# A change to a kernel

A Trainium2 kernel in raw Bass. Each change is traced through the code before it is run; then its result is given, and at the end why.

## The inputs

From the reference program:

~~~python
kernel_name = 'mk_adj_preln_d2_adj_r2_d8d229'
~~~

The reference program's inputs, by name, type and shape:

~~~text
x: float32 [3327, 256]
adj: float32 [3327, 3327]
L0_gnn_W: float32 [256, 256]
L0_gnn_b: float32 [256]
L1_gnn_W1: float32 [256, 64]
L1_gnn_W2: float32 [64, 64]
L1_gnn_W3: float32 [256, 64]
L1_gnn_U1: float32 [2, 256, 256]
L1_gnn_U2: float32 [2, 256, 256]
L1_gnn_U3: float32 [2, 256, 256]
L1_gnn_gamma: float32 [256]
L1_gnn_beta: float32 [256]
~~~

## The kernel

This version passes the check below. Parts that the changes do not touch are left out, as marked.

~~~python
import math
import numpy as np
import concourse.bass as bass
from concourse import mybir
class Idx:
    def __init__(self, g, off, base=0, unroll=2):
        self.g, self.off, self.base, self.unroll = g, off, base, unroll
        self.static = isinstance(g, int)
        self.t = unroll * g + off
        self.n = unroll * g + (off + base)
        self.slot = off % 2
        self.third = off % 3
        self.use = unroll // 2 * g + (off + base) // 2
        self.use_here = unroll // 2 * g + off // 2
    def __add__(self, d):
        return Idx(self.g, self.off + d, self.base, self.unroll)
    def inside(self, tiles):
        return not self.static or 0 <= self.t < tiles
    def ring(self, per, c):
        s = per * (self.off + self.base) + c
        return s % 2, per * (self.unroll // 2) * self.g + s // 2
def gnn_program(nc, x, adj, W, b, W1, W2, W3, U1, U2, U3, gamma, beta, out):
    f32, f16, i32 = mybir.dt.float32, mybir.dt.float16, mybir.dt.int32
    ALU, ACT, AX = mybir.AluOpType, mybir.ActivationFunctionType, mybir.AxisListType
    P = 128
    N, D = x.shape
    DA = W2.shape[0]
    KD = D // P
    T = -(-N // P)
    NP = T * P
    LAST = N - (T - 1) * P
    EPS = 1e-5
    SCALE = 1024.0
    NUCLEUS = 0.9
    CW = 512
    LCH = [(c, min(CW, N - c)) for c in range(0, N, CW)]
    TCH = [(c, min(7, T - c)) for c in range(0, T, 7)]
    HCH = [(c, min(8, T - c)) for c in range(0, T, 8)]
    NL, NT, NH = len(LCH), len(TCH), len(HCH)
# ... lines 40 to 74 left out
    q_d = nc.dram_tensor("q_d", [2, T, DA, P], f32, kind="Internal").ap()
    x1_d = nc.dram_tensor("x1_d", [P, T * D], f32, kind="Internal").ap()
    y_d = nc.dram_tensor("y_d", [T, P, D], f32, kind="Internal").ap()
# ... lines 78 to 82 left out
    def sem(name):
        if name not in sem_names:
            sem_names[name] = nc.alloc_semaphore(name)
        return sem_names[name]
    def sem2(name):
        return [sem(f"{name}_{u}") for u in range(2)]
    region = sb("region", [P, T * 2 * D], f32)
    xa = sb("xa", [P, T, D], f32)
    keys = sb("keys", [P, NP], f32)
# ... lines 92 to 95 left out
    junk_v = sb("junk_v", [P, NP], f16)
    junk_a = sb("junk_a", [P, NP], f16)
    fb_sb = sb("fb_sb", [P, 4 * D], f16)
    pt = [sb(f"pt{u}", [P, 7 * P], f32) for u in range(2)]
    parts = region[:, 0:T * D].bitcast(f16).rearrange("p (t c) -> p t c", c=2 * D)
    yall = region[:, 0:T * D].rearrange("p (t d) -> p t d", d=D)
# ... lines 102 to 104 left out
    x_all = pb_all[:, 0:T * D].rearrange("p (t d) -> p t d", d=D)
    ident = sb("ident", [P, P], f32)
    ident16 = sb("ident16", [P, P], f16)
    padone = sb("padone", [P, 1], f32)
    early = below[:, :]
    w_sb = early[:, 0:KD * D].rearrange("p (k d) -> p k d", d=D)
    b_bc = early[:, KD * D:(KD + 1) * D]
    e0 = (KD + 1) * D
# ... lines 113 to 118 stand in the diff
    w3_sb = sb("w3_sb", [P, KD, DA], f32)
    u_sb = sb("u_sb", [P, 3, KD, D], f32)
    stats = sb("stats", [P, T, 6], f32)
    mv = sb("mv", [P, T, 2], f32)
    ve = sb("ve", [P, T], f32)
    sd = sb("sd", [P, T], f32)
    lt = sb("lt", [P, T], f32)
    ly = sb("ly", [P, T, 1], f32)
    lb = sb("lb", [P, T, 1], f32)
# ... lines 128 to 138 left out
    t256 = [sb(f"t256_{u}", [P, 2, D], f32) for u in range(2)]
    xf_sb = [sb(f"xf_sb{u}", [P, D], f32) for u in range(2)]
    xb_sb = [sb(f"xb_sb{u}", [P, D], f32) for u in range(2)]
    xo_sb = [sb(f"xo_sb{u}", [P, D], f32) for u in range(2)]
    xk_sb = sb("xk_sb", [P, D], f32)
    zt = sb("zt", [P, 6, P], f32)
    y_sb = [sb(f"y_sb{u}", [P, D], f32) for u in range(2)]
    qs = [sb(f"qs{u}", [P, P], f32) for u in range(2)]
# ... lines 147 to 188 left out
    ones_r, cand, rest, same, rank, top, run, taken, edges_r, full, peaks = (small[:, a:a + w] for a, w in zip(starts, widths))
    pairs = [nc.alloc_psum_tensor(f"banks{2 * i}", [P, 2 * CW], f32) for i in range(4)]
    bank = [pairs[i // 2][:, i % 2 * CW:(i % 2 + 1) * CW] for i in range(8)]
# ... lines 192 to 194 left out
    class Chain:
        def __init__(self, eng, name, base=0):
            self.eng, self.sem, self.base, self.count = eng, sem(name), base, 0
        def link(self, ins, hold=False):
            self.count += 1
            ins.then_inc(self.sem, 1)
            self.eng.wait_ge(self.sem, self.base + self.count)
            if hold:
                nc.vector.memset(tick[:, 0:1], 0.0)
        def add(self, ins):
            self.count += 1
            ins.then_inc(self.sem, 1)
        def wait(self):
            self.eng.wait_ge(self.sem, self.base + self.count)
# ... lines 209 to 229 stand in the diff
        with eng.Fori(0, groups) as g:
            for u in range(unroll):
# ... lines 232 to 241 stand in the diff
    with nc.Block() as block:
        @block.sync
        def _(sp):
            sp.wait_ge(sem("x_pad_clear"), 1)
            sp.dma_start(x_all[:, 0:XH, :], x[0:XH * P, :].rearrange("(t p) d -> p t d", p=P)).then_inc(sem("x_loaded"), 16)
            sp.dma_start(x_all[:, XH:T - 1, :], x[XH * P:(T - 1) * P, :].rearrange("(t p) d -> p t d", p=P)).then_inc(sem("x_loaded"), 16)
            even = LAST - LAST % 16
            for r0, r1 in ((0, even), (even, LAST)):
                if r1 > r0:
                    sp.dma_start(x_all[r0:r1, T - 1, :], x[(T - 1) * P + r0:(T - 1) * P + r1, :]).then_inc(sem("x_loaded"), 16)
            sp.dma_start(w_sb[:, :, :], W.rearrange("(k p) n -> p k n", p=P)).then_inc(sem("w_loaded"), 16)
            sp.dma_start(b_bc, bc(b)).then_inc(sem("w_loaded"), 16)
            sp.dma_start(w1_sb[:, :, :], W1.rearrange("(k p) n -> p k n", p=P)).then_inc(sem("w_loaded"), 16)
            sp.dma_start(w3_sb[:, :, :], W3.rearrange("(k p) n -> p k n", p=P)).then_inc(sem("w_loaded"), 16)
            sp.dma_start(w2_sb, W2).then_inc(sem("w_loaded"), 16)
# ... lines 257 to 263 stand in the diff
                                sp.dma_start(adj_in[j.slot][r0:r1, 0:N], adj[(T - 1) * P + r0:(T - 1) * P + r1, :])\
                                    .then_inc(sem("adj_last_loaded"), 16)
                    else:
                        sp.dma_start(adj_in[j.slot][:, 0:N], adj_t[dyn(j)]).then_inc(sem2("adj_loaded")[j.slot], 16)
                if i.inside(T):
                    sp.wait_ge(sem2("at_ready")[i.slot], NH * (i.use + 1))
# ... lines 270 to 275 stand in the diff
        @block.gpsimd
        def _(pool):
            nc.gpsimd.memset(ident[:, :], 0.0).then_inc(sem("const_chain"), 1)
            nc.gpsimd.memset(padone[:, :], 1.0).then_inc(sem("const_chain"), 1)
            for u in range(2):
                nc.gpsimd.memset(adj_in[u][:, N:NP], 0.0).then_inc(sem("adj_pad"), 1)
            pool.wait_ge(sem("const_chain"), 2)
            nc.gpsimd.affine_select(out=ident[:, :], in_=ident[:, :], compare_op=ALU.not_equal, fill=1.0, base=0,
                                    pattern=[[-1, P]], channel_multiplier=1).then_inc(sem("const_chain"), 1)
            nc.gpsimd.affine_select(out=padone[:, :], in_=padone[:, :], compare_op=ALU.is_ge, fill=0.0, base=-LAST,
# ... lines 286 to 307 stand in the diff
            nc.scalar.activation(wq_sb[:, :, :].rearrange("p k c -> p (k c)"), bank[5][:, 0:KD * DA], ACT.Copy).then_inc(sem("wq"), 1)
            act.wait_ge(sem("adj_pad"), 2)
            def body(i):
                j = i + 2
                if j.inside(T):
                    if j.static and j.t == T - 1:
# ... lines 314 to 324 stand in the diff
                    nc.scalar.activation(zt[:, 0:KD, :], bank[4][:, 0:KD * P].rearrange("p (k c) -> p k c", c=P), ACT.Copy,
                                         scale=1.0 / SCALE).then_inc(sem("aggT"), 1)
                if i.inside(T):
                    act.wait_ge(sem2("agg_psum")[i.slot], i.use + 1)
# ... lines 329 to 338 stand in the diff
            dve.wait_ge(sem("x_loaded"), 16 * (3 + (1 if LAST % 16 and LAST > 16 else 0)))
            with dve.Fori(0, T // 4) as g:
                for u in range(4):
                    nc.vector.bn_stats(stats[:, 4 * g + u, :], x_all[:, 4 * g + u, :]).then_inc(sem("ln_stats"), 1)
            for t in range(T // 4 * 4, T):
                nc.vector.bn_stats(stats[:, t, :], x_all[:, t, :]).then_inc(sem("ln_stats"), 1)
            dve.wait_ge(sem("ln_stats"), 1 * T)
            for t in range(T):
                nc.vector.bn_aggr(mv[:, t, :], stats[:, t, :]).then_inc(sem("ln_mv"), 1)
            dve.wait_ge(sem("ln_mv"), 1 * T)
            layernorm_scalars(dve, 0, SCALE)
            dve.wait_ge(sem("w_loaded"), 16 * 5)
# ... lines 351 to 357 stand in the diff
                        dve.wait_ge(sem2("tr_psum")[s], use + 1)
# ... lines 359 to 366 stand in the diff
                    dve.wait_ge(sem("cs_tmp"), j.n + 1)
                    nc.vector.tensor_tensor(colsum[:, :], colsum[:, :], cs_tmp[:, :], ALU.add).then_inc(sem("colsum"), 1)
                if i.inside(T):
                    dve.wait_ge(sem2("agg_lo")[i.slot], i.use + 1)
                    dve.wait_ge(sem2("agg_used")[i.slot], i.use)
                    nc.vector.tensor_tensor(xf_sb[i.slot][:, :], bank[2 + i.slot][:, 0:D], t256[i.slot][:, 0, :], ALU.add)\
                        .then_inc(sem2("agg_sum")[i.slot], 1)
                k = i + -1
                if k.inside(T):
# ... lines 376 to 383 stand in the diff
            pe.wait_ge(sem("consts"), 2)
            pe.wait_ge(sem("const_chain"), 3)
            for k in range(KD):
                last = nc.tensor.transpose(bank[4][0:DA, k * P:(k + 1) * P], w1_sb[:, k, :], ident[:, :])
            last.then_inc(sem("w1t_psum"), 1)
            pe.wait_ge(sem("w1t"), 1)
            for k in range(KD):
# ... lines 391 to 426 stand in the diff
                    pe.wait_ge(sem("hw_done"), k.n)
# ... lines 428 to 433 stand in the diff
        def _(sp):
            sp.wait_ge(sem("x1"), T)
# ... lines 436 to 447 stand in the diff
        def _(dve):
            ch = Chain(dve, "mid_chain")
            ch.link(nc.vector.tensor_tensor(colsum[:, T - 1:T], colsum[:, T - 1:T], padone[:, :], ALU.add))
            ch.link(nc.vector.reciprocal(rdeg[:, :, 0], colsum[:, :]))
            ch.link(nc.vector.tensor_scalar(lt[:, :], colsum[:, :], 1.0, 1e-12, ALU.add, ALU.max))
            ch.link(nc.vector.reciprocal(cinv[:, :, 0], lt[:, :]))
            ch.link(nc.vector.tensor_scalar(lt[:, :], rowsum[:, :, 0], 1.0, 1e-12, ALU.add, ALU.max))
# ... lines 455 to 471 left out
            with dve.Fori(0, T // 4) as g:
                for u in range(4):
                    nc.vector.bn_stats(stats[:, 4 * g + u, :], x_all[:, 4 * g + u, :]).then_inc(sem("ln_stats"), 1)
            for t in range(T // 4 * 4, T):
                nc.vector.bn_stats(stats[:, t, :], x_all[:, t, :]).then_inc(sem("ln_stats"), 1)
            dve.wait_ge(sem("ln_stats"), 2 * T)
            for t in range(T):
# ... lines 479 to 535 stand in the diff
        AB, EARLY, SUB = ACT_BISECTIONS[s], EARLY_BISECTIONS[s], ROUGH[s]
        G, R = SEGMENTS[s], SORTED[s]
        def S(name):
            return sem(f"step_{name}")
        def S2(name):
            return sem2(f"step_{name}")
        def step_sweep(eng, body):
            sweep(eng, -2, 3, (T - 8) // 6, T + 2, body, base=s * T, unroll=6)
        def after(eng, name, i, per=1, more=0):
            if not i.static or i.n > 0:
                eng.wait_ge(S(name), per * i.n + more)
        with nc.Block() as block:
            @block.sync
            def _(sp):
                def body(i):
# ... lines 551 to 567 left out
                    if not first and i.inside(T):
                        sp.wait_ge(S2("y_stored")[i.slot], 16 * i.use)
                        sp.dma_start(y_sb[i.slot][:, :], y_d[dyn(i)]).then_inc(S2("y_loaded")[i.slot], 16)
                    if first and k.inside(T):
                        sp.wait_ge(S2("xo")[k.slot], k.use + 1)
                        sp.dma_start(xa_d[dyn(k)], xo_sb[k.slot][:, :]).then_inc(S2("xo_stored")[k.slot], 16)
                        sp.wait_ge(S2("fb_lo")[k.slot], 2 * (k.use + 1))
# ... lines 575 to 591 stand in the diff
                    for v in pb:
                        nc.gpsimd.memset(v[:, N:NP], 0.0).then_inc(S("p_pad"), 1)
                def body(i):
                    j, k = i + 1, i + -1
                    if j.inside(T):
                        pool.wait_ge(S2("at_loaded")[j.slot], 16 * (j.use + 1))
                        nc.gpsimd.tensor_tensor(at[j.slot][:, j.t, :], at[j.slot][:, j.t, :], ident16[:, :], ALU.add)\
                            .then_inc(S2("st_ready")[j.slot], 1)
                    if first and k.inside(T):
                        pool.wait_ge(S2("fb_hi")[k.slot], 3 * (k.use + 1))
                        nc.gpsimd.tensor_tensor(fb_sb[:, D:2 * D], xf_sb[k.slot][:, :], fb_sb[:, 0:D], ALU.subtract)\
                            .then_inc(S2("fb_lo")[k.slot], 1)
# ... lines 604 to 609 stand in the diff
                def bisect(j, n):
                    u = j.third
                    p, o, ln = pb[u][:, 0:N], over[u], log_t[u]
                    ch = Chain(act, "step_bisect", base=ACT_LINKS[s] * j.t + ACT_LINKS[0] * T * s)
                    ch.count = HALVES[s][n]
# ... lines 615 to 653 left out
                def body(i):
# ... lines 655 to 657 left out
                    def finish(n):
                        if j.inside(T):
                            for q in late[:n]:
                                bisect(j, q)
                        del late[:n]
# ... lines 663 to 694 left out
                    if k.inside(T):
                        act.wait_ge(S("fbT_psum"), k.n + 1)
                        act.wait_ge(S("z_psum"), k.n)
                        nc.scalar.activation(zt[:, 0:4, :].rearrange("p k c -> p (k c)"), bank[7][:, :], ACT.Copy,
                                             scale=(1.0 / SCALE if first else 1.0)).then_inc(S("fbT"), 1)
# ... lines 700 to 712 left out
                    if first and k.inside(T):
# ... lines 714 to 716 left out
                        nc.scalar.activation(fb[:, 0:D], xf_sb[k.slot][:, :], ACT.Copy).then_inc(S2("fb_hi")[k.slot], 1)
                        act.wait_ge(S2("fb_lo")[1 - k.slot], 2 * (k + 1).use)
                        nc.scalar.activation(xk_sb[:, :], xb_sb[k.slot][:, :], ACT.Copy, scale=kappa[:, :]).then_inc(S2("fb_hi")[k.slot], 1)
# ... lines 720 to 726 stand in the diff
                W8 = (N + 1) // G
                aim = AIM[s]
                if first:
# ... lines 730 to 741 left out
                    last = nc.vector.memset(below[:, N:N + 8], 0.0)
# ... lines 743 to 890 left out
                        nc.vector.tensor_tensor(y_sb[k.slot][:, :], bank[7][:, 0:D], xa[:, k.t, :], ALU.add).then_inc(S2("y_done")[k.slot], 1)
# ... lines 892 to 913 left out
                def settle(i, ch):
                    p, d = pb[i.third][:, 0:N], below[:, 0:N]
                    with dve.If(look(i, 1) > 0):
# ... lines 917 to 931 left out
                        c2.link(nc.vector.tensor_tensor(p, p, d, ALU.subtract), hold=True)
                        assert c2.count == 4, c2.count
                    with dve.Else():
                        ch.wait()
                        dve.sem_inc(S("any_un"), 1)
                        dve.sem_inc(S("settle_1"), 4)
# ... lines 938 to 943 stand in the diff
                        dve.wait_ge(S2("xo")[i.slot], i.use)
                        nc.vector.reciprocal(rkept[i.slot][:, :], run9[:, 0:1]).then_inc(S("masked"), 1)
                    else:
# ... lines 947 to 953 stand in the diff
                    pe.wait_ge(S2("q_loaded")[j.slot], 16 * (j.use + 1))
                    before, k = j + -1, j + -3
                    for c, (c0, w) in enumerate(LCH):
                        if c >= 4:
                            pe.wait_ge(S("logits_free"), NL * j.n + c - 3)
                        else:
                            if before.inside(T):
                                pe.wait_ge(S("logits_free"), NL * before.n + (5, 6, 7, 4)[c])
                            if k.inside(T):
                                sl, use = k.ring(NT, NT - 2 + c // 2)
# ... lines 964 to 966 left out
                def body(i):
# ... lines 968 to 1019 left out
                    if i.inside(T):
# ... lines 1021 to 1024 left out
                        for n in range(1 if first else 2):
                            for t in range(T):
                                mov = parts[:, t, :] if first else parts_fb[:, t, n * 2 * D:(n + 1) * 2 * D]
                                last = nc.tensor.matmul(bank[5 + n][:, :], at[i.slot][:, t, :], mov, start=(t == 0), stop=(t == T - 1))
                        last.then_inc(S("sx_psum"), 1)
                    if k.inside(T):
                        pe.wait_ge(S("fbT"), k.n + 1)
                        pe.wait_ge(S("xoT"), k.n + 1)
                        for q in range(6):
                            last = nc.tensor.matmul(bank[7][:, 0:D], zt[:, q, :], u_sb[:, q // KD, q % KD, :],
                                                    start=(q == 0), stop=(q == 5))
                        if first:
                            for n, w in enumerate((wq_sb, w3_sb)):
                                for c in range(KD):
                                    last = nc.tensor.matmul(bank[7][0:DA, D + n * P:D + (n + 1) * P], w[:, c, :], zt[:, 4 + c, :],
                                                            start=(c == 0), stop=(c == KD - 1))
                        last.then_inc(S("z_psum"), 1)
# ... lines 1042 to 1100 stand in the diff
    import numpy as _np
    import concourse.bacc as _bacc
# ... lines 1103 to 1114 left out
~~~

## The check

Each version is built for the chip and then run in the instruction-level simulator with its race detector on. The run must end, and the outputs must be finite and agree with the reference within bounds. A version can fail by a data race, a semaphore race, a deadlock, NaN or inf, wrong values, a read of memory that it has not written, or a refusal by the build. The simulator fills memory that was never written with NaN and refuses most reads of bytes that still belong to an earlier tile. The race detector takes semaphore waits and drains, with what follows from them, as order. Queue order serves between TensorE's matmuls and transposes, except in the row-tile case below; on another engine it does not order a compute instruction's write after an earlier compute instruction's read, whatever the distance. It also counts as data races, when nothing orders them, two engines on one PSUM bank and 32-partition quadrant, reads included; two matmuls from different row tiles of one tiling mode into one bank and quadrant; and two Pool instructions in which different Q7 cores both read or both write the same 16 partitions, the cores being counted from each operand's start partition. A wait on an engine's compute instruction covers its earlier compute instructions. Most reads of SBUF or PSUM bytes last written under another tensor's name are refused, padding included.

## Change 1, to the kernel above

~~~diff
--- before.py
+++ after.py
@@ -113,6 +113,10 @@
     w1_sb = early[:, e0:e0 + KD * DA].rearrange("p (k d) -> p k d", d=DA)
     w1t_sb = early[0:DA, e0 + KD * DA:e0 + KD * (DA + P)].rearrange("p (k d) -> p k d", d=P)
     w2_sb = early[0:DA, e0 + KD * (DA + P):e0 + KD * (DA + P) + DA]
+    GROUPS = [(t, min(4, T - t)) for t in range(0, T, 4)]
+    q4 = [early[0:DA, (4 + u) * CW:(5 + u) * CW] for u in range(2)]
+    xT = [v[:, :].bitcast(f32)[:, 0:KD * CW].rearrange("p (k c) -> p k c", c=CW) for v in (junk_v, junk_a)]
+    x1_in = region[:, T * D:2 * T * D].rearrange("p (t d) -> p t d", d=D)
     gamma_bc = keys[:, 0:D]
     beta_bc = keys[:, D:2 * D]
     wq_sb = sb("wq_sb", [P, KD, DA], f32)
@@ -209,21 +213,26 @@
         def all_done(self):
             self.eng.wait_ge(self.sem, self.base + self.count)
             nc.vector.memset(tick[:, 0:1], 0.0)
+    def inverse_deviation(dve, call, name, base, scale, t0, t1):
+        ch = Chain(dve, name, base=base)
+        ts = slice(t0, t1)
+        ch.link(nc.vector.tensor_scalar(ve[:, ts], mv[:, ts, 1], EPS, None, ALU.add))
+        dve.sem_inc(sem("ln_var"), 1)
+        dve.wait_ge(sem("ln_sqrt"), call + 1)
+        ch.link(nc.vector.reciprocal(sd[:, ts], sd[:, ts]))
+        ch.link(nc.vector.tensor_tensor(lt[:, ts], sd[:, ts], sd[:, ts], ALU.mult))
+        ch.link(nc.vector.tensor_tensor(lt[:, ts], lt[:, ts], ve[:, ts], ALU.mult))
+        ch.link(nc.vector.tensor_scalar(lt[:, ts], lt[:, ts], -0.5 * scale, 1.5 * scale, ALU.mult, ALU.add))
+        ch.link(nc.vector.tensor_tensor(ly[:, ts, 0], sd[:, ts], lt[:, ts], ALU.mult))
+        return ch
     def layernorm_scalars(dve, call, scale):
-        ch = Chain(dve, "ln_chain", base=7 * call)
-        ch.link(nc.vector.tensor_scalar(ve[:, :], mv[:, :, 1], EPS, None, ALU.add))
-        ch.eng.sem_inc(sem("ln_var"), 1)
-        dve.wait_ge(sem("ln_sqrt"), call + 1)
-        ch.link(nc.vector.reciprocal(sd[:, :], sd[:, :]))
-        ch.link(nc.vector.tensor_tensor(lt[:, :], sd[:, :], sd[:, :], ALU.mult))
-        ch.link(nc.vector.tensor_tensor(lt[:, :], lt[:, :], ve[:, :], ALU.mult))
-        ch.link(nc.vector.tensor_scalar(lt[:, :], lt[:, :], -0.5 * scale, 1.5 * scale, ALU.mult, ALU.add))
-        ch.link(nc.vector.tensor_tensor(ly[:, :, 0], sd[:, :], lt[:, :], ALU.mult))
+        ch = inverse_deviation(dve, call, "ln_chain", 7 * call, scale, 0, T)
         ch.link(nc.vector.tensor_tensor(lt[:, :], mv[:, :, 0], ly[:, :, 0], ALU.mult))
+        assert ch.count == 7
         nc.vector.tensor_scalar(lb[:, :, 0], lt[:, :], -1.0, None, ALU.mult).then_inc(sem("ln_ready"), 1)
-    def layernorm_sqrt(act, call):
+    def layernorm_sqrt(act, call, t0=0, t1=T):
         act.wait_ge(sem("ln_var"), call + 1)
-        nc.scalar.activation(sd[:, :], ve[:, :], ACT.Sqrt).then_inc(sem("ln_sqrt"), 1)
+        nc.scalar.activation(sd[:, t0:t1], ve[:, t0:t1], ACT.Sqrt).then_inc(sem("ln_sqrt"), 1)
     def sweep(eng, first, loop_from, groups, last, body, base=0, unroll=2):
         for i in range(first, loop_from):
             body(Idx(0, i, base, unroll))
@@ -232,10 +241,16 @@
                 body(Idx(g, loop_from + u, base, unroll))
         for i in range(loop_from + unroll * groups, last):
             body(Idx(0, i, base, unroll))
+    OUT_GROUPS = [(t, 6) for t in range(0, T - 2, 6)]
     def dyn(i):
         return i.t
+    def adj_ahead(body):
+        for i in (-2, -1):
+            body(Idx(0, i))
     def adj_sweep(eng, body):
-        sweep(eng, -2, 3, (T - 6) // 2, T + 1, body)
+        sweep(eng, 0, 3, (T - 6) // 2, T + 1, body)
+    DVE_SPLIT = [t for t in range(T) if t % 5 in (1, 3)]
+    ACT_SPLIT = [t for t in range(T) if t not in DVE_SPLIT]
     def bc(v):
         return v.partition_broadcast(P)
     XH = T // 2
@@ -257,7 +272,7 @@
             def body(i):
                 j = i + 2
                 if j.inside(T):
-                    sp.wait_ge(sem2("adj_in_free")[j.slot], j.use)
+                    sp.wait_ge(sem2("adj16_ready")[j.slot], j.use)
                     if j.static and j.t == T - 1:
                         for r0, r1 in ((0, even), (even, LAST)):
                             if r1 > r0:
@@ -270,6 +285,7 @@
                     sp.dma_start(adjT_d[dyn(i)], at[i.slot][:, :, :].rearrange("p t c -> p (t c)"))\
                         .then_inc(sem2("at_stored")[i.slot], 16)
             adj_t = adj[0:(T - 1) * P, :].rearrange("(t p) n -> t p n", p=P)
+            adj_ahead(body)
             adj_sweep(sp, body)
             for u in range(2):
                 sp.wait_ge(sem2("at_stored")[u], 16 * (T // 2))
@@ -286,22 +302,12 @@
                                     pattern=[[0, 1]], channel_multiplier=1).then_inc(sem("consts"), 1)
             pool.wait_ge(sem("const_chain"), 3)
             nc.gpsimd.tensor_copy(ident16[:, :], ident[:, :]).then_inc(sem("consts"), 1)
-            def low(i):
-                pool.wait_ge(sem2("norm_hi")[i.slot], i.use + 1)
-                nc.gpsimd.tensor_tensor(parts[:, i.t, D:2 * D], xo_sb[i.slot][:, :], parts[:, i.t, 0:D], ALU.subtract)\
-                    .then_inc(sem2("norm_lo")[i.slot], 1)
-            sweep(pool, 0, 2, T // 2 - 1, T, low)
+            for q, t in enumerate(ACT_SPLIT):
+                pool.wait_ge(sem("split_hi"), q + 1)
+                nc.gpsimd.tensor_tensor(parts[:, t, D:2 * D], xo_sb[q % 2][:, :], parts[:, t, 0:D], ALU.subtract)\
+                    .then_inc(sem("split_lo"), 1)
         @block.scalar
         def _(act):
-            layernorm_sqrt(act, 0)
-            act.wait_ge(sem("ln_ready"), 1)
-            def split(i):
-                act.wait_ge(sem2("norm_lo")[i.slot], i.use)
-                nc.scalar.activation(xo_sb[i.slot][:, :], x_all[:, i.t, :], ACT.Relu, bias=lb[:, i.t, :], scale=ly[:, i.t, :])\
-                    .then_inc(sem2("normed")[i.slot], 1)
-                act.wait_ge(sem2("normed")[i.slot], i.use + 1)
-                nc.scalar.activation(parts[:, i.t, 0:D], xo_sb[i.slot][:, :], ACT.Copy).then_inc(sem2("norm_hi")[i.slot], 1)
-            sweep(act, 0, 2, T // 2 - 1, T, split)
             act.wait_ge(sem("w1t_psum"), 1)
             nc.scalar.activation(w1t_sb[:, :, :].rearrange("p k c -> p (k c)"), bank[4][0:DA, 0:KD * P], ACT.Copy).then_inc(sem("w1t"), 1)
             act.wait_ge(sem("wq_psum"), 1)
@@ -314,11 +320,11 @@
                         act.wait_ge(sem("adj_last_loaded"), 16 * (2 if LAST % 16 and LAST > 16 else 1))
                     else:
                         act.wait_ge(sem2("adj_loaded")[j.slot], 16 * (j.use + 1))
-                    act.wait_ge(sem2("adj16_free")[j.slot], j.use)
+                    if i.inside(T):
+                        sl, use = i.ring(NH, NH - 1)
+                        act.wait_ge(sem2("tr_psum")[sl], use + 1)
                     nc.scalar.activation(adj16[j.slot], adj_in[j.slot], ACT.Copy, accum_out=rowsum[:, j.t, :])\
                         .then_inc(sem2("adj16_ready")[j.slot], 1)
-                    act.wait_ge(sem2("adj16_ready")[j.slot], j.use + 1)
-                    act.sem_inc(sem2("adj_in_free")[j.slot], 1)
                 k = i + -1
                 if k.inside(T):
                     act.wait_ge(sem("aggT_psum"), k.n + 1)
@@ -329,10 +335,19 @@
                     act.wait_ge(sem2("agg_sum")[i.slot], i.use)
                     nc.scalar.activation(t256[i.slot][:, 0, :], bank[2 + i.slot][:, D:2 * D], ACT.Copy)\
                         .then_inc(sem2("agg_lo")[i.slot], 1)
+            adj_ahead(body)
+            layernorm_sqrt(act, 0)
+            act.wait_ge(sem("ln_ready"), 1)
+            for q, t in enumerate(ACT_SPLIT):
+                if q >= 2:
+                    act.wait_ge(sem("split_lo"), q - 1)
+                nc.scalar.activation(xo_sb[q % 2][:, :], x_all[:, t, :], ACT.Relu, bias=lb[:, t, :], scale=ly[:, t, :])\
+                    .then_inc(sem("split_normed"), 1)
+                act.wait_ge(sem("split_normed"), q + 1)
+                nc.scalar.activation(parts[:, t, 0:D], xo_sb[q % 2][:, :], ACT.Copy).then_inc(sem("split_hi"), 1)
             adj_sweep(act, body)
         @block.vector
         def _(dve):
-            ch = Chain(dve, "x_stats_chain")
             half = LAST - LAST % 32
             nc.vector.memset(x_all[half:P, T - 1, :], 0.0).then_inc(sem("x_pad_clear"), 1)
             nc.vector.memset(colsum[:, :], 0.0).then_inc(sem("colsum"), 1)
@@ -351,7 +366,7 @@
             def body(i):
                 j = i + 1
                 if j.inside(T):
-                    dve.wait_ge(sem2("at_used")[j.slot], j.use)
+                    dve.wait_ge(sem2("agg_psum")[j.slot], j.use)
                     dve.wait_ge(sem2("at_stored")[j.slot], 16 * j.use)
                     for c, (t0, n) in enumerate(HCH):
                         s, use = j.ring(NH, c)
@@ -359,8 +374,7 @@
                         nc.vector.tensor_copy(at[j.slot][:, t0:t0 + n, :],
                                               bank16(s)[:, 0:n * P].rearrange("p (t c) -> p t c", c=P))\
                             .then_inc(sem2("at_ready")[j.slot], 1)
-                        dve.wait_ge(sem2("at_ready")[j.slot], NH * j.use + c + 1)
-                        dve.sem_inc(sem2("tr_free")[s], 1)
+                    dve.wait_ge(sem2("at_ready")[j.slot], NH * (j.use + 1))
                     cols = LAST if (j.static and j.t == T - 1) else P
                     dve.wait_ge(sem("colsum"), j.n + 1)
                     nc.vector.tensor_reduce(cs_tmp[:, :], at[j.slot][:, :, 0:cols], AX.X, ALU.add).then_inc(sem("cs_tmp"), 1)
@@ -376,8 +390,21 @@
                     dve.wait_ge(sem("hw_psum"), k.n + 1)
                     nc.vector.scalar_tensor_tensor(out=xa[:, k.t, :], in0=b_bc, scalar=rowsum[:, k.t, :],
                                                    in1=bank[5][:, 0:D], op0=ALU.mult, op1=ALU.add).then_inc(sem("hw_done"), 1)
+            adj_ahead(body)
+            ch = Chain(dve, "split_chain")
+            for q in range(0, len(DVE_SPLIT), 2):
+                two = [(u, DVE_SPLIT[q + u]) for u in range(2) if q + u < len(DVE_SPLIT)]
+                for u, t in two:
+                    ch.add(nc.vector.tensor_scalar(xf_sb[u][:, :], x_all[:, t, :], ly[:, t, :], lb[:, t, :], ALU.mult, ALU.add))
+                ch.wait()
+                for u, t in two:
+                    ch.add(nc.vector.tensor_scalar(parts[:, t, 0:D], xf_sb[u][:, :], 0.0, None, ALU.max))
+                ch.wait()
+                for u, t in two:
+                    nc.vector.scalar_tensor_tensor(out=parts[:, t, D:2 * D], in0=xf_sb[u][:, :], scalar=0.0, in1=parts[:, t, 0:D],
+                                                   op0=ALU.max, op1=ALU.subtract).then_inc(sem("split_lo_v"), 1)
+                dve.wait_ge(sem("split_lo_v"), q + len(two))
             adj_sweep(dve, body)
-            _ = ch
         @block.tensor
         def _(pe):
             pe.wait_ge(sem("w_loaded"), 16 * 5)
@@ -391,36 +418,34 @@
                 last = nc.tensor.matmul(bank[5][:, k * DA:(k + 1) * DA], w1t_sb[:, k, :], w2_sb, start=True, stop=True)
             last.then_inc(sem("wq_psum"), 1)
             pe.wait_ge(sem("wq"), 1)
-            for u in range(2):
-                pe.wait_ge(sem2("norm_lo")[u], T // 2)
             def body(i):
                 j, k = i + 1, i + -1
                 if j.inside(T):
                     pe.wait_ge(sem2("adj16_ready")[j.slot], j.use + 1)
                     for c, (t0, n) in enumerate(HCH):
                         s, use = j.ring(NH, c)
-                        pe.wait_ge(sem2("tr_free")[s], use)
+                        before, n0 = (j, c - 1) if c >= 2 else (j + -1, NH - 1 + c)
+                        if before.inside(T):
+                            pe.wait_ge(sem2("at_ready")[before.slot], NH * before.use + n0)
                         for t in range(n):
                             last = nc.tensor.transpose(bank16(s)[:, t * P:(t + 1) * P],
                                                        adj16[j.slot][:, (t0 + t) * P:(t0 + t + 1) * P], ident16[:, :])
                         last.then_inc(sem2("tr_psum")[s], 1)
-                        if c == NH - 1:
-                            pe.wait_ge(sem2("tr_psum")[s], use + 1)
-                            pe.sem_inc(sem2("adj16_free")[j.slot], 1)
                 if k.inside(T):
                     pe.wait_ge(sem2("agg_sum")[k.slot], k.use + 1)
                     for c in range(KD):
                         last = nc.tensor.transpose(bank[4][:, c * P:(c + 1) * P], xf_sb[k.slot][:, c * P:(c + 1) * P], ident[:, :])
                     last.then_inc(sem("aggT_psum"), 1)
                 if i.inside(T):
+                    if i.static and i.t == 0:
+                        pe.wait_ge(sem("split_lo"), len(ACT_SPLIT))
+                        pe.wait_ge(sem("split_lo_v"), len(DVE_SPLIT))
                     pe.wait_ge(sem2("at_ready")[i.slot], NH * (i.use + 1))
                     pe.wait_ge(sem2("agg_sum")[i.slot], i.use)
                     for t in range(T):
                         last = nc.tensor.matmul(bank[2 + i.slot][:, :], at[i.slot][:, t, :], parts[:, t, :],
                                                 start=(t == 0), stop=(t == T - 1))
                     last.then_inc(sem2("agg_psum")[i.slot], 1)
-                    pe.wait_ge(sem2("agg_psum")[i.slot], i.use + 1)
-                    pe.sem_inc(sem2("at_used")[i.slot], 1)
                 if k.inside(T):
                     pe.wait_ge(sem("aggT"), k.n + 1)
                     pe.sem_inc(sem2("agg_used")[k.slot], 1)
@@ -428,6 +453,7 @@
                     for c in range(KD):
                         last = nc.tensor.matmul(bank[5][:, 0:D], zt[:, c, :], w_sb[:, c, :], start=(c == 0), stop=(c == KD - 1))
                     last.then_inc(sem("hw_psum"), 1)
+            adj_ahead(body)
             adj_sweep(pe, body)
     with nc.Block() as block:
         @block.sync
@@ -436,12 +462,12 @@
             sp.dma_start(x1_d, x_all[:, :, :].rearrange("p t d -> p (t d)")).then_inc(sem("x1_stored"), 16)
             for n, u in enumerate((U1, U2, U3)):
                 sp.dma_start(u_sb[:, n, :, :], u[0].rearrange("(k p) n -> p k n", p=P)).then_inc(sem("u_loaded"), 16)
-            def body(i):
-                sp.wait_ge(sem2("q_out")[i.slot], i.use + 1)
-                sp.dma_start(q_d[0, dyn(i)], qs[i.slot][0:DA, :]).then_inc(sem2("q_stored")[i.slot], 16)
-            sweep(sp, 0, 2, T // 2 - 1, T, body)
+            for g, (t0, n) in enumerate(GROUPS):
+                sp.wait_ge(sem("q_out"), g + 1)
+                sp.dma_start(q_d[0, t0:t0 + n].rearrange("t d p -> d t p"), q4[g % 2][:, 0:n * P].rearrange("d (t p) -> d t p", p=P))\
+                    .then_inc(sem2("q_stored")[g % 2], 16)
             for u in range(2):
-                sp.wait_ge(sem2("q_stored")[u], 16 * (T // 2))
+                sp.wait_ge(sem2("q_stored")[u], 16 * ((len(GROUPS) + 1 - u) // 2))
             sp.wait_ge(sem("x1_stored"), 16)
             sp.wait_ge(sem("u_loaded"), 48)
         @block.vector
@@ -479,57 +505,65 @@
                 nc.vector.bn_aggr(mv[:, t, :], stats[:, t, :]).then_inc(sem("ln_mv"), 1)
             dve.wait_ge(sem("ln_mv"), 2 * T)
             layernorm_scalars(dve, 1, 1.0)
-            def body(i):
-                dve.wait_ge(sem2("norm_hi")[i.slot], i.use + 1 + T // 2)
-                nc.vector.scalar_tensor_tensor(out=parts[:, i.t, D:2 * D], in0=xo_sb[i.slot][:, :], scalar=SCALE,
-                                               in1=parts[:, i.t, 0:D], op0=ALU.mult, op1=ALU.subtract)\
-                    .then_inc(sem2("norm_lo")[i.slot], 1)
-                dve.wait_ge(sem2("qk_psum")[i.slot], i.use + 1)
-                dve.wait_ge(sem2("q_stored")[i.slot], 16 * i.use)
-                nc.vector.tensor_copy(qs[i.slot][0:DA, :], bank[2 + i.slot][0:DA, 0:P]).then_inc(sem2("q_out")[i.slot], 1)
-                nc.vector.tensor_copy(keys[0:DA, bass.ds(i.t * P, P)], bank[2 + i.slot][0:DA, P:2 * P])\
-                    .then_inc(sem2("qk_done")[i.slot], 1)
-            sweep(dve, 0, 2, T // 2 - 1, T, body)
+            for g, (t0, n) in enumerate(GROUPS):
+                for t in range(t0, t0 + n):
+                    dve.wait_ge(sem("hi_done"), t + 1)
+                    nc.vector.scalar_tensor_tensor(out=parts[:, t, D:2 * D], in0=xa[:, t, :], scalar=SCALE,
+                                                   in1=parts[:, t, 0:D], op0=ALU.mult, op1=ALU.subtract).then_inc(sem("lo_done"), 1)
+                dve.wait_ge(sem("qk_psum"), g + 1)
+                if g >= 2:
+                    dve.wait_ge(sem2("q_stored")[g % 2], 16 * (g // 2))
+                nc.vector.tensor_copy(q4[g % 2][:, 0:n * P], bank[4 + 2 * (g % 2)][0:DA, 0:n * P]).then_inc(sem("q_out"), 1)
+                nc.vector.tensor_copy(keys[0:DA, t0 * P:(t0 + n) * P], bank[5 + 2 * (g % 2)][0:DA, 0:n * P]).then_inc(sem("k_out"), 1)
         @block.gpsimd
         def _(pool):
             pool.wait_ge(sem("ratio"), 1)
             nc.gpsimd.partition_all_reduce(ratio_all[:, :], ratio[:, :], P, bass.bass_isa.ReduceOp.max).then_inc(sem("ratio_all"), 1)
-            def body(i):
-                pool.wait_ge(sem2("normed")[i.slot], i.use + 1 + T // 2)
-                nc.gpsimd.tensor_copy(xa[:, i.t, :], xo_sb[i.slot][:, :]).then_inc(sem2("xa_copied")[i.slot], 1)
-            sweep(pool, 0, 2, T // 2 - 1, T, body)
+            for t in range(T):
+                pool.wait_ge(sem("xa_done"), t + 1)
+                nc.gpsimd.tensor_scalar(parts[:, t, 0:D], xa[:, t, :], SCALE, None, ALU.mult).then_inc(sem("hi_done"), 1)
         @block.scalar
         def _(act):
             layernorm_sqrt(act, 1)
             act.wait_ge(sem("ln_ready"), 2)
-            def body(i):
-                act.wait_ge(sem2("xa_copied")[i.slot], i.use)
-                act.wait_ge(sem2("norm_lo")[i.slot], i.use + T // 2)
-                act.wait_ge(sem2("XT_psum")[i.slot], i.use)
-                nc.scalar.activation(xo_sb[i.slot][:, :], x_all[:, i.t, :], ACT.Relu, bias=lb[:, i.t, :], scale=ly[:, i.t, :])\
-                    .then_inc(sem2("normed")[i.slot], 1)
-                act.wait_ge(sem2("normed")[i.slot], i.use + 1 + T // 2)
-                nc.scalar.activation(parts[:, i.t, 0:D], xo_sb[i.slot][:, :], ACT.Copy, scale=SCALE).then_inc(sem2("norm_hi")[i.slot], 1)
-                act.wait_ge(sem2("XT_psum")[i.slot], i.use + 1)
-                act.wait_ge(sem2("qk_psum")[i.slot], i.use)
-                nc.scalar.activation(t256[i.slot][:, 0, :], bank[i.slot][:, 0:D], ACT.Copy).then_inc(sem2("XT")[i.slot], 1)
-            sweep(act, 0, 2, T // 2 - 1, T, body)
+            def turned(g):
+                n = GROUPS[g][1] * P
+                act.wait_ge(sem("XT_psum"), g + 1)
+                if g >= 2:
+                    act.wait_ge(sem("qk_psum"), g - 1)
+                for c in range(KD):
+                    nc.scalar.activation(xT[g % 2][:, c, 0:n], bank[2 * (g % 2) + c][:, 0:n], ACT.Copy).then_inc(sem("XT"), 1)
+            for g, (t0, n) in enumerate(GROUPS):
+                for t in range(t0, t0 + n):
+                    nc.scalar.activation(xa[:, t, :], x_all[:, t, :], ACT.Relu, bias=lb[:, t, :], scale=ly[:, t, :])\
+                        .then_inc(sem("xa_done"), 1)
+                if g > 0:
+                    turned(g - 1)
+            turned(len(GROUPS) - 1)
         @block.tensor
         def _(pe):
-            def body(i):
-                pe.wait_ge(sem2("normed")[i.slot], i.use + 1 + T // 2)
-                pe.wait_ge(sem2("XT")[i.slot], i.use)
+            def turn(g):
+                t0, n = GROUPS[g]
+                pe.wait_ge(sem("xa_done"), t0 + n)
+                if g >= 2:
+                    pe.wait_ge(sem("XT"), KD * (g - 1))
                 for c in range(KD):
-                    last = nc.tensor.transpose(bank[i.slot][:, c * P:(c + 1) * P], xo_sb[i.slot][:, c * P:(c + 1) * P], ident[:, :])
-                last.then_inc(sem2("XT_psum")[i.slot], 1)
-                pe.wait_ge(sem2("XT")[i.slot], i.use + 1)
-                pe.wait_ge(sem2("qk_done")[i.slot], i.use)
-                for n, w in enumerate((wq_sb, w3_sb)):
+                    for t in range(n):
+                        last = nc.tensor.transpose(bank[2 * (g % 2) + c][:, t * P:(t + 1) * P], xa[:, t0 + t, c * P:(c + 1) * P], ident[:, :])
+                last.then_inc(sem("XT_psum"), 1)
+            turn(0)
+            for g, (t0, n) in enumerate(GROUPS):
+                if g + 1 < len(GROUPS):
+                    turn(g + 1)
+                pe.wait_ge(sem("XT"), KD * (g + 1))
+                if g >= 2:
+                    pe.wait_ge(sem("q_out"), g - 1)
+                    pe.wait_ge(sem("k_out"), g - 1)
+                for q, w in enumerate((wq_sb, w3_sb)):
                     for c in range(KD):
-                        last = nc.tensor.matmul(bank[2 + i.slot][0:DA, n * P:(n + 1) * P], w[:, c, :],
-                                                t256[i.slot][:, 0, c * P:(c + 1) * P], start=(c == 0), stop=(c == KD - 1))
-                last.then_inc(sem2("qk_psum")[i.slot], 1)
-            sweep(pe, 0, 2, T // 2 - 1, T, body)
+                        last = nc.tensor.matmul(bank[4 + 2 * (g % 2) + q][0:DA, 0:n * P], w[:, c, :], xT[g % 2][:, c, 0:n * P],
+                                                start=(c == 0), stop=(c == KD - 1))
+                last.then_inc(sem("qk_psum"), 1)
     def diffusion_step(s):
         first = s == 0
         row = slice(s * DA, (s + 1) * DA)
@@ -575,17 +609,39 @@
                         sp.dma_start(fb_d[dyn(k)], fb_sb[:, :]).then_inc(S2("fb_stored")[k.slot], 16)
                         sp.wait_ge(S("qk_done"), k.n + 1)
                         sp.dma_start(q_d[1, dyn(k)], qo[:, :]).then_inc(S("qo_stored"), 16)
-                    if k.inside(T):
+                    if k.inside(T) and (first or not k.static or k.t < T - 2):
                         sp.wait_ge(S2("y_done")[k.slot], k.use + 1)
                         sp.dma_start(y_d[dyn(k)], y_sb[k.slot][:, :]).then_inc(S2("y_stored")[k.slot], 16)
+                    if not first and i.static and i.t == T - 1:
+                        sp.wait_ge(S("logits_psum"), NL * 2 * T)
+                        sp.dma_start(gamma_bc, bc(gamma)).then_inc(sem("scale_in"), 16)
+                        sp.dma_start(beta_bc, bc(beta)).then_inc(sem("scale_in"), 16)
+                        sp.wait_ge(S("sx_psum"), 2 * T)
+                        sp.dma_start(x1_in.rearrange("p t d -> p (t d)"), x1_d).then_inc(sem("x1_in"), 16)
+                        for u in range(2):
+                            sp.wait_ge(S2("y_stored")[u], 16 * (T - 1))
+                        for h, (t0, n) in enumerate(OUT_GROUPS):
+                            sp.dma_start(yall[:, t0:t0 + n, :], y_d[t0:t0 + n].rearrange("t p d -> p t d")).then_inc(sem("y_in"), 16)
                 step_sweep(sp, body)
                 if first:
                     sp.wait_ge(S("qo_stored"), 16 * T)
                     for u in range(2):
                         sp.wait_ge(S2("xo_stored")[u], 16 * (T // 2))
                         sp.wait_ge(S2("fb_stored")[u], 16 * (T // 2))
-                for u in range(2):
-                    sp.wait_ge(S2("y_stored")[u], 16 * (s + 1) * (T // 2))
+                    for u in range(2):
+                        sp.wait_ge(S2("y_stored")[u], 16 * (T // 2))
+                else:
+                    for t0, n in OUT_GROUPS:
+                        sp.wait_ge(sem("out_done"), t0 + n)
+                        sp.dma_start(out[t0 * P:(t0 + n) * P, :].rearrange("(t p) d -> p t d", p=P), yall[:, t0:t0 + n, :])\
+                            .then_inc(sem("out_stored"), 16)
+                    sp.wait_ge(sem("out_done"), T)
+                    sp.dma_start(out[(T - 2) * P:(T - 1) * P, :], yall[:, T - 2, :]).then_inc(sem("out_stored"), 16)
+                    even = LAST - LAST % 16
+                    for r0, r1 in ((0, even), (even, LAST)):
+                        if r1 > r0:
+                            sp.dma_start(out[(T - 1) * P + r0:(T - 1) * P + r1, :], yall[r0:r1, T - 1, :]).then_inc(sem("out_stored"), 16)
+                    sp.wait_ge(sem("out_stored"), 16 * (len(OUT_GROUPS) + (3 if LAST % 16 and LAST > 16 else 2)))
             @block.gpsimd
             def _(pool):
                 if first:
@@ -604,6 +660,11 @@
                         nc.gpsimd.tensor_tensor(fb_sb[:, 3 * D:4 * D], xk_sb[:, :], fb_sb[:, 2 * D:3 * D], ALU.subtract)\
                             .then_inc(S2("fb_lo")[k.slot], 1)
                 step_sweep(pool, body)
+                if not first:
+                    pool.wait_ge(sem("scale_in"), 32)
+                    pool.wait_ge(sem("x1_in"), 16)
+                    for t in range(T):
+                        nc.gpsimd.tensor_tensor(x1_in[:, t, :], x1_in[:, t, :], beta_bc, ALU.add).then_inc(sem("x1_beta"), 1)
             @block.scalar
             def _(act):
                 act.wait_ge(S("search_consts"), 1)
@@ -720,7 +781,11 @@
                         act.wait_ge(S2("fb_hi")[k.slot], 3 * k.use + 2)
                         nc.scalar.activation(fb[:, 2 * D:3 * D], xk_sb[:, :], ACT.Copy).then_inc(S2("fb_hi")[k.slot], 1)
                     begin(len(soon))
+                    if not first and i.static and i.t == T - 1:
+                        layernorm_sqrt(act, 2, 0, T - 2)
                 step_sweep(act, body)
+                if not first:
+                    layernorm_sqrt(act, 3, T - 2, T)
             @block.vector
             def _(dve):
                 K = 2 + BISECTIONS[s]
@@ -938,6 +1003,25 @@
                         dve.sem_inc(S("settle_2"), TAKE * FEW_ROUNDS)
                         dve.sem_inc(S("settle_3"), TAKE * ALL_ROUNDS)
                         dve.sem_inc(S("unsettled"), 1)
+                def finish(t0, t1):
+                    ch = Chain(dve, "aggregate", base=t0)
+                    for t in range(t0, t1):
+                        ch.add(nc.vector.bn_aggr(mv[:, t, :], stats[:, t, :]))
+                    ch.wait()
+                    inverse_deviation(dve, 3 if t0 else 2, "out_chain", 6 if t0 else 0, 1.0, t0, t1)
+                    dve.wait_ge(sem("scale_in"), 32)
+                    for h, (u0, n) in enumerate(OUT_GROUPS if t0 == 0 else [(t0, t1 - t0)]):
+                        if t0 == 0:
+                            dve.wait_ge(sem("y_in"), 16 * len(OUT_GROUPS))
+                        for t in range(u0, u0 + n):
+                            y = y_sb[t % 2][:, :] if t0 else yall[:, t, :]
+                            nc.vector.scalar_tensor_tensor(out=yall[:, t, :], in0=y, scalar=mv[:, t, 0:1], in1=gamma_bc,
+                                                           op0=ALU.subtract, op1=ALU.mult).then_inc(sem("out_scaled"), 1)
+                        dve.wait_ge(sem("out_scaled"), u0 + n)
+                        dve.wait_ge(sem("x1_beta"), u0 + n)
+                        for t in range(u0, u0 + n):
+                            nc.vector.scalar_tensor_tensor(out=yall[:, t, :], in0=yall[:, t, :], scalar=ly[:, t, :], in1=x1_in[:, t, :],
+                                                           op0=ALU.mult, op1=ALU.add).then_inc(sem("out_done"), 1)
                 def body(i):
                     if i.inside(T):
                         settle(i, search(i))
@@ -947,7 +1031,15 @@
                         take_logits(i + 2)
                         spread(i + -1)
                         add_z(i + -2)
+                    if not first and i.static and i.t == T - 1:
+                        for u in range(2):
+                            dve.wait_ge(S2("y_done")[u], T - 1)
+                        finish(0, T - 2)
                 step_sweep(dve, body)
+                if not first:
+                    for u in range(2):
+                        dve.wait_ge(S2("y_done")[u], T)
+                    finish(T - 2, T)
             @block.tensor
             def _(pe):
                 def logits(j):
@@ -1042,59 +1134,6 @@
                 step_sweep(pe, body)
     diffusion_step(0)
     diffusion_step(1)
-    H = T // 4 * 2
-    OUT_PARTS = ((0, H), (H, T))
-    with nc.Block() as block:
-        @block.sync
-        def _(sp):
-            sp.dma_start(gamma_bc, bc(gamma)).then_inc(sem2("out_in")[0], 16)
-            sp.dma_start(beta_bc, bc(beta)).then_inc(sem2("out_in")[0], 16)
-            for h, (t0, t1) in enumerate(OUT_PARTS):
-                sp.dma_start(yall[:, t0:t1, :], y_d[t0:t1].rearrange("t p d -> p t d")).then_inc(sem2("out_in")[h], 16)
-                sp.dma_start(xa[:, t0:t1, :].rearrange("p t d -> p (t d)"), x1_d[:, t0 * D:t1 * D]).then_inc(sem2("out_in")[h], 16)
-            def body(i):
-                sp.wait_ge(sem2("o_done")[i.slot], i.use + 1)
-                sp.dma_start(out_t[dyn(i)], xo_sb[i.slot][:, :]).then_inc(sem2("o_stored")[i.slot], 16)
-            out_t = out[0:(T - 1) * P, :].rearrange("(t p) n -> t p n", p=P)
-            sweep(sp, 0, 2, (T - 1) // 2 - 1, T - 1, body)
-            i = Idx(0, T - 1)
-            sp.wait_ge(sem2("o_done")[i.slot], i.use + 1)
-            even = LAST - LAST % 16
-            for r0, r1 in ((0, even), (even, LAST)):
-                if r1 > r0:
-                    sp.dma_start(out[(T - 1) * P + r0:(T - 1) * P + r1, :], xo_sb[i.slot][r0:r1, :]).then_inc(sem("o_last_stored"), 16)
-            sp.wait_ge(sem("o_last_stored"), 16 * (2 if LAST % 16 and LAST > 16 else 1))
-            sp.wait_ge(sem2("o_stored")[0], 16 * (T // 2))
-            sp.wait_ge(sem2("o_stored")[1], 16 * (T // 2 - 1))
-        @block.scalar
-        def _(act):
-            layernorm_sqrt(act, 2)
-            act.wait_ge(sem("ln_ready"), 3)
-            def body(i):
-                act.wait_ge(sem2("o_done")[i.slot], i.use)
-                nc.scalar.activation(xf_sb[i.slot][:, :], yall[:, i.t, :], ACT.Identity, bias=lb[:, i.t, :], scale=ly[:, i.t, :])\
-                    .then_inc(sem2("normed")[i.slot], 1)
-            for h, (t0, t1) in enumerate(OUT_PARTS):
-                act.wait_ge(sem2("out_in")[h], 64 if h == 0 else 32)
-                sweep(act, t0, t0 + 2, (t1 - t0) // 2 - 1, t1, body)
-        @block.vector
-        def _(dve):
-            for u in range(2):
-                dve.wait_ge(sem2("step_y_done")[u], T)
-            for t in range(T):
-                nc.vector.bn_aggr(mv[:, t, :], stats[:, t, :]).then_inc(sem("ln_mv"), 1)
-            dve.wait_ge(sem("ln_mv"), 3 * T)
-            layernorm_scalars(dve, 2, 1.0)
-            def body(i):
-                ch = Chain(dve, "ln_chain", base=21 + 2 * i.n)
-                dve.wait_ge(sem2("normed")[i.slot], i.use + 1 + T)
-                ch.link(nc.vector.tensor_tensor(xb_sb[i.slot][:, :], xf_sb[i.slot][:, :], gamma_bc, ALU.mult))
-                ch.link(nc.vector.tensor_tensor(xb_sb[i.slot][:, :], xb_sb[i.slot][:, :], beta_bc, ALU.add))
-                dve.wait_ge(sem2("o_stored")[i.slot], 16 * i.use)
-                nc.vector.tensor_tensor(xo_sb[i.slot][:, :], xb_sb[i.slot][:, :], xa[:, i.t, :], ALU.add).then_inc(sem2("o_done")[i.slot], 1)
-            for h, (t0, t1) in enumerate(OUT_PARTS):
-                dve.wait_ge(sem2("out_in")[h], 64 if h == 0 else 32)
-                sweep(dve, t0, t0 + 2, (t1 - t0) // 2 - 1, t1, body)
 _INS = ["x", "adj", "L0_gnn_W", "L0_gnn_b", "L1_gnn_W1", "L1_gnn_W2", "L1_gnn_W3",
         "L1_gnn_U1", "L1_gnn_U2", "L1_gnn_U3", "L1_gnn_gamma", "L1_gnn_beta"]
 def kernel(**inputs):
~~~

### Trace

**Step 1. The hunks in order.**
- Views: `GROUPS`, `q4` (in `below`), `xT` (junk_v and junk_a as f32), `x1_in` (second half of `region`).
- `inverse_deviation` is factored out; `layernorm_sqrt` takes a range.
- `OUT_GROUPS`, `adj_ahead`, `DVE_SPLIT`, `ACT_SPLIT`; `adj_sweep` starts at 0.
- Adjacency block: relay semaphores `adj_in_free`, `adj16_free`, `tr_free`, `at_used` are replaced by the producers' own; the split into `parts` is shared by ACT/Pool and DVE, after `adj_ahead`.
- Middle block: Q and K in groups of four tiles, PSUM banks 0-7; `xa_done`, `hi_done`, `lo_done`, `XT`, `qk_psum`, `q_out`, `k_out`.
- Step 1: last two `y_d` stores dropped; output work joins the sweep through `finish`; the final block is removed.

**Step 2. Sizes.** `(5, 6, 7, 4)[c]` fits NL = 7, and `OUT_GROUPS` tiles T-2 by six, so T = 26 fits (N in 3201..3328), NH = 4, D = 256, KD = 2. GROUPS has 7 entries, the last (24, 2). `q4` covers columns 2048 to 3071 of `below`, which reaches N+8; the early weights end at 768+128+256+64 = 1216. `xT` needs 1024 of 1664 f32 columns. All fit.

**Step 3. ACT overwriting `adj16`.** For tile j = i+2 ACT waits on `i.ring(NH, NH - 1)`. At i=0: s=3, slot 1, use 1, so `tr_psum[1] >= 2`, which is tile 0's chunk 3. In the loop the value is 4g+(4·off+3)//2+1, that is 2t+2. PE's last transpose covers its earlier ones, so `adj16` is free. SP's reload of `adj_in` waits on `adj16_ready`, posted by the ACTIVATE that reads it: tile 2 needs 1. Good.

**Step 4. Transpose banks without `tr_free`.** Tile 0: chunks 0 and 1 wait for nothing; chunk 2 waits `at_ready[0] >= 1`, chunk 3 for 2. Tile 1: chunk 0 uses `(j-1, 3)`, so tile 0's chunk 2 has been copied out; chunk 1 needs 4. Each is exactly the previous user of that bank. `at` is rewritten after `agg_psum[j.slot] >= j.use`: tile 2 needs 1, tile 0's aggregate. No gap.

**Step 5. Does the new order deadlock?** ACT does w1t, wq and two adjacency tiles before its square root. DVE's `layernorm_scalars` waits for that root before DVE's `adj_ahead`. ACT's early work needs only SP loads, Pool constants and PE weight work. PE's body(-1) stops at chunk 2 until DVE copies, which follows the root. PE's body(0) waits for both splits at its aggregate; DVE's split comes after DVE's body(-1), already served, and PE's chunk 2 of tile 1 waits on DVE's body(0), after its split. No cycle.

**Step 6. Does DVE read `lb` too early?** The write `nc.vector.tensor_scalar(lb[:, :, 0], ...)` posts `ln_ready`, and DVE itself never waits on it. The Trainium skill's Vector engine page says the drain does not make a same-engine read after write safe. Between the two stands body(-1), with `dve.wait_ge(sem2("at_ready")[j.slot], NH * (j.use + 1))` on four later DVE copies. A wait on an engine's compute instruction covers its earlier compute instructions, so `lb` is complete before the split reads it. This closes only because `adj_ahead(body)` precedes the split.

**Step 7. The split.** DVE gets 1,3,6,8,11,13,16,18,21,23 (10 tiles), ACT 16. ACT's q reuses `xo_sb[q%2]` after `split_lo >= q-1`, Pool's finish of q-2. DVE's pair waits after each stage, and `split_lo_v >= q+len(two)` covers the reads of `xf_sb` before the next pair. The low part is max(xf,0) − hi, the same value. PE waits 16 and 10 at i=0, which `sweep(eng, 0, ...)` makes static.

**Step 8. Middle block.** ACT writes `xa` after `ln_ready >= 2`. Pool's hi waits `xa_done`, DVE's lo waits `hi_done`. For g=2: transposes into bank 0 wait `XT >= 2` (group 0 copied); ACT's `xT[0]` waits `qk_psum >= 1`; PE into banks 4 and 5 waits `q_out`, `k_out >= 1`; `q4[0]` waits `q_stored[0] >= 16`. At g=6, n=2: `XT >= 14` is the total, 7·2. Final stores: 4 in slot 0, 3 in slot 1. ACT issues group 1's `xa` before `turned(0)`, so PE's `turn(1)` is served. 512 f32 columns fill one bank. At any time the engines touch different banks.

**Step 9. SP's output loads.** At i=25 SP waits `logits_psum` before overwriting `keys`, and `sx_psum >= 52` before overwriting `region`, whose halves step 1 reads as `parts_fb`. `y_stored[u] >= 16*25`: step 0 gives 13 per slot, step 1 tiles 0..23 give 12. The store of k precedes this code in the body; SP's definition of k is left out, yet the load of tile i already waits for the store of tile i-2, so that store must be issued in an earlier body. Tile 23's store is therefore issued.

**Step 10. `finish` inside the DVE sweep: a cycle?** DVE stops at the end of body 25, having done settle(25), spread(24), add_z(23). It needs ACT's body 25, SP's loads and Pool's beta adds. Pool's step 1 work ends at tile 25's `st_ready`. SP needs PE's sx for tile 25, which stands before that body's z. Nothing printed makes those wait on DVE's body 26; left-out PE and ACT lines could, and are not guessed at.

**Step 11. `finish` counts.** `y_done >= 25`, then 26, per slot: 13+12 and 13+13. "aggregate": 24, then base 24 plus 2. "out_chain": 6 links, base 6 next. `ln_var` and `ln_sqrt` reach 3, then 4, matching calls 2 and 3. `out_scaled` and `out_done` run to 24, then 26. Tiles 24 and 25 come from `y_sb[0]` and `y_sb[1]`, which no later load replaces. `yall[:, 24:26]` is written after `scale_in` and `y_in`; `y_in` was behind SP's `sx_psum` wait. The `out_stored` total is 4+3 (or 2). Whether `y_done` also covers the statistics is in left-out lines; the old final block relied on the same wait before `bn_aggr`, though with a block end between.

**Step 12. Values and legality.** ((y−mean)·gamma)·ly + (x1+beta) equals the old expression. Pool touches SBUF only; all two-input DVE operands start at partition 0.

**Step 13. Weighing.** No fault was found. The riskiest new access is DVE's read of `lb` in the split, closed by the `at_ready` wait in body(-1). The residual risk is a cycle or unordered statistics through unseen step lines. The forecast is a pass.

Verdict before the run: it passes the check (chance of passing: 83 in 100).

### Result

The version passed the check. It also gave the right result on a Trainium2 chip.

## Why change 1 passed

A near version was refused by the build:

~~~text
AssertionError: tensor_scalar on nc.gpsimd: op0=add and op1=pow must each be one of bypass, add, subtract, mult, max, min, is_equal, is_gt, is_ge, is_le, is_lt, the Pool engine's TENSOR_SCALAR op set (neuron-cc: NCC_IXCG966 "Instruction engine check failed (Pool)"; a bit-vector op pair is a Vector-engine-only form there, NCC_IBIR766). not_equal and the bit-vector ops run on nc.vector.tensor_scalar; divide, pow, mod and abs_max on neither engine's tensor_scalar
  line 343, in gnn_program: @block.vector
  line 358, in _: layernorm_scalars(dve, 0, SCALE)
  line 227, in layernorm_scalars: ch = inverse_deviation(dve, "ln_chain", 7 * call, scale, 0, T)
[cut]
~~~

From that version to this one:

~~~diff
--- before.py
+++ after.py
@@ -214,9 +214,11 @@
             self.eng.wait_ge(self.sem, self.base + self.count)
             nc.vector.memset(tick[:, 0:1], 0.0)
-    def inverse_deviation(dve, name, base, scale, t0, t1):
+    def inverse_deviation(dve, call, name, base, scale, t0, t1):
         ch = Chain(dve, name, base=base)
         ts = slice(t0, t1)
-        ch.add(nc.vector.tensor_scalar(ve[:, ts], mv[:, ts, 1], EPS, None, ALU.add))
-        ch.link(nc.gpsimd.tensor_scalar(sd[:, ts], mv[:, ts, 1], EPS, -0.5, ALU.add, ALU.pow))
+        ch.link(nc.vector.tensor_scalar(ve[:, ts], mv[:, ts, 1], EPS, None, ALU.add))
+        dve.sem_inc(sem("ln_var"), 1)
+        dve.wait_ge(sem("ln_sqrt"), call + 1)
+        ch.link(nc.vector.reciprocal(sd[:, ts], sd[:, ts]))
         ch.link(nc.vector.tensor_tensor(lt[:, ts], sd[:, ts], sd[:, ts], ALU.mult))
         ch.link(nc.vector.tensor_tensor(lt[:, ts], lt[:, ts], ve[:, ts], ALU.mult))
@@ -225,8 +227,11 @@
         return ch
     def layernorm_scalars(dve, call, scale):
-        ch = inverse_deviation(dve, "ln_chain", 7 * call, scale, 0, T)
+        ch = inverse_deviation(dve, call, "ln_chain", 7 * call, scale, 0, T)
         ch.link(nc.vector.tensor_tensor(lt[:, :], mv[:, :, 0], ly[:, :, 0], ALU.mult))
         assert ch.count == 7
         nc.vector.tensor_scalar(lb[:, :, 0], lt[:, :], -1.0, None, ALU.mult).then_inc(sem("ln_ready"), 1)
+    def layernorm_sqrt(act, call, t0=0, t1=T):
+        act.wait_ge(sem("ln_var"), call + 1)
+        nc.scalar.activation(sd[:, t0:t1], ve[:, t0:t1], ACT.Sqrt).then_inc(sem("ln_sqrt"), 1)
     def sweep(eng, first, loop_from, groups, last, body, base=0, unroll=2):
         for i in range(first, loop_from):
@@ -332,4 +337,5 @@
                         .then_inc(sem2("agg_lo")[i.slot], 1)
             adj_ahead(body)
+            layernorm_sqrt(act, 0)
             act.wait_ge(sem("ln_ready"), 1)
             for q, t in enumerate(ACT_SPLIT):
@@ -519,4 +525,5 @@
         @block.scalar
         def _(act):
+            layernorm_sqrt(act, 1)
             act.wait_ge(sem("ln_ready"), 2)
             def turned(g):
@@ -775,5 +782,9 @@
                         nc.scalar.activation(fb[:, 2 * D:3 * D], xk_sb[:, :], ACT.Copy).then_inc(S2("fb_hi")[k.slot], 1)
                     begin(len(soon))
+                    if not first and i.static and i.t == T - 1:
+                        layernorm_sqrt(act, 2, 0, T - 2)
                 step_sweep(act, body)
+                if not first:
+                    layernorm_sqrt(act, 3, T - 2, T)
             @block.vector
             def _(dve):
@@ -998,5 +1009,5 @@
                         ch.add(nc.vector.bn_aggr(mv[:, t, :], stats[:, t, :]))
                     ch.wait()
-                    inverse_deviation(dve, "out_chain", 6 if t0 else 0, 1.0, t0, t1)
+                    inverse_deviation(dve, 3 if t0 else 2, "out_chain", 6 if t0 else 0, 1.0, t0, t1)
                     dve.wait_ge(sem("scale_in"), 32)
                     for h, (u0, n) in enumerate(OUT_GROUPS if t0 == 0 else [(t0, t1 - t0)]):
~~~

The place nearest to a build refusal is `inverse_deviation`. This version uses only `add`, `mult` and `reciprocal` on `nc.vector`, and takes the root on ScalarE: `nc.scalar.activation(sd[:, t0:t1], ve[:, t0:t1], ACT.Sqrt)`. The handshake holds: `ve` is linked before `dve.sem_inc(sem("ln_var"), 1)`, and `dve.wait_ge(sem("ln_sqrt"), call + 1)` precedes the reciprocal. Calls 0, 1, 2 and 3 each have one matching `layernorm_sqrt`.

The near version instead formed `sd` with `nc.gpsimd.tensor_scalar(..., EPS, -0.5, ALU.add, ALU.pow)`. The deciding rule is the message's: `pow` is outside Pool's TENSOR_SCALAR op set, and on neither engine's `tensor_scalar`. The traceback reaches that function from `layernorm_scalars(dve, 0, SCALE)`, so no program was made; how its Pool write would have been ordered was not run. The Pool `tensor_scalar` kept in this version uses `ALU.mult`, which is in the set.

The easiest race would be in the split: DVE reads `lb` without waiting on `ln_ready`. A skill page says DVE's drain does not order a same-engine read after write. `dve.wait_ge(sem2("at_ready")[j.slot], NH * (j.use + 1))`, in `adj_ahead(body)` before the split, waits on later DVE copies and so covers the write.

The trace in hindsight. The forecast was right. Steps 3, 4 and 6 decided it: the direct producer waits replace the removed relays, and `at_ready` covers `lb`. Recounted: 6 links plus one make 7; the splits are 10 and 16; `XT` ends at 14; slot 1 needs 25 `y_stored` increments.

Step 12 tested Pool's memory but not its operations, the rule the near version broke. In step 2, T = 26 was inferred. Steps 9, 10 and 11 rested on left-out lines: `parts_fb`, the step's PE and ACT waits, and the statistics. The pass settles, for the simulator, the doubts about a cycle and unordered statistics.

To carry over. When a change moves arithmetic to Pool, check each op of a `tensor_scalar` against that engine's op set, not only its memory. When relay semaphores are removed, match each remaining wait to the last reader or writer of the reused buffer.
